# A change to a kernel

A Trainium2 kernel in Tile for eight cores. Each change is traced through the code before it is run; then its result is given, and at the end why.

## The inputs

From the reference program:

~~~python
kernel_name = 'mk_recurrent_d2_jaxref_r8_0ba7a1'
~~~

The reference program's inputs, by name, type and shape, before any split over the cores:

~~~text
L0_attn_x: bfloat16 [4, 256, 512]
L0_attn_wq: bfloat16 [512, 512]
L0_attn_wk: bfloat16 [512, 512]
L0_attn_wv: bfloat16 [512, 512]
L0_attn_wo: bfloat16 [512, 512]
L0_ffn_gate_w: bfloat16 [8, 512]
L0_ffn_gate_b: bfloat16 [8]
L0_ffn_expert_w: bfloat16 [8, 512, 512]
L0_ffn_expert_b: bfloat16 [8, 512]
L1_attn_w_qkv: bfloat16 [768, 512]
L1_attn_b_qkv: bfloat16 [768]
L1_attn_w_dense: bfloat16 [512, 512]
L1_attn_b_dense: bfloat16 [512]
L1_ffn_router_w: bfloat16 [4, 512]
L1_ffn_A: bfloat16 [4, 16, 512]
L1_ffn_B: bfloat16 [4, 512, 16]
~~~

## The kernel

This version passes the check below.

~~~python
import numpy as np
import ml_dtypes
import concourse.bass as bass
from concourse import mybir
from concourse.libnrt import (
    PhysicalAddress,
    get_dma_mask_from_physical,
    logical_to_physical_core_id,
)
F32 = mybir.dt.float32
BF = mybir.dt.bfloat16
H = mybir.dt.float16
U32 = mybir.dt.uint32
ALU = mybir.AluOpType
ACTF = mybir.ActivationFunctionType
AX = mybir.AxisListType
NEG = -1.0e30
EPS = 1e-5
def input_shard_spec():
    return {
        "L0_attn_x": (("core_a", "core_b"), None, None),
        "L0_attn_wq": ("hbm", None),
        "L0_attn_wk": ("hbm", None),
        "L0_attn_wv": ("hbm", None),
        "L1_attn_w_qkv": ("hbm", None),
        "L1_attn_b_qkv": ("hbm",),
    }
def _tables():
    p = np.arange(128)
    th = np.arange(256).astype(np.float32)
    inv = (1.0 / np.float32(1e6) ** (np.arange(0, 16, 2, dtype=np.float32) / np.float32(16))).astype(np.float32)
    fr = (th[:, None] * inv[None, :]).astype(np.float32)
    emb = np.concatenate([fr, fr], -1)
    c1, s1 = np.cos(emb), np.sin(emb)
    s1 = np.concatenate([-s1[:, :8], s1[:, 8:]], -1)
    c0, s0 = np.cos(th), np.sin(th)
    tab = np.zeros((128, 80), np.float32)
    for b in range(2):
        r = p + 128 * b
        tab[:, 3 * b], tab[:, 3 * b + 1], tab[:, 3 * b + 2] = c0[r], s0[r], -s0[r]
        tab[:, 16 + 16 * b : 32 + 16 * b] = c1[r]
        tab[:, 48 + 16 * b : 64 + 16 * b] = s1[r]
    cst = np.zeros((128, 520), np.float32)
    cst[:, 0:128] = np.eye(128)
    cst[:, 256:384] = np.where(p[None, :] > p[:, None], NEG, 0)
    cst[:, 384:512] = np.where(p[:, None] > p[None, :], NEG, 0)
    cst[:, 512:520] = np.arange(8)[None, :]
    return tab, cst.astype(ml_dtypes.bfloat16)
def _pair_target(arm):
    me = arm.logical
    rank = me % 8
    dst = me - rank + (rank ^ 1)
    ps, pd = _phys(arm, me), _phys(arm, dst)
    return PhysicalAddress.from_phys(pd), get_dma_mask_from_physical(ps, pd)
def _phys(arm, logical):
    return logical_to_physical_core_id(logical, arm.node_id_4, trn_type="TRN2")
def _to_zero(arm, rank):
    me = arm.logical - arm.logical % 8 + rank
    ps, pd = _phys(arm, me), _phys(arm, arm.logical - arm.logical % 8)
    return PhysicalAddress.from_phys(pd), get_dma_mask_from_physical(ps, pd)
def kernel(tc, ins, outs):
    nc = tc.nc
    v, s, g, te, sy = nc.vector, nc.scalar, nc.gpsimd, nc.tensor, nc.sync
    tab_np, cst_np = _tables()
    tab_d = nc.inline_tensor(tab_np, name="tab_d")
    cst_d = nc.inline_tensor(cst_np, name="cst_d")
    idh_d = nc.inline_tensor(np.eye(128, dtype=np.float16), name="idh_d")
    x = ins["L0_attn_x"]
    out = outs[0]
    groups = [list(range(8))]
    ENG = mybir.EngineType
    with (
        tc.sbuf_pool(name="one", bufs=1) as one,
        tc.sbuf_pool(name="wk", bufs=2) as wk,
        tc.psum_pool(name="psA", bufs=6) as psA,
        tc.psum_pool(name="psB", bufs=1) as psB,
        tc.psum_pool(name="psY", bufs=1) as psY,
    ):
        xt = [one.tile([128, 512], BF, name=f"x{b}") for b in range(2)]
        sy.dma_start(out=xt[0][:], in_=x[0, 0:128, :])
        s.dma_start(out=xt[1][:], in_=x[0, 128:256, :])
        cst = one.tile([128, 520], BF, name="cst")
        idh = one.tile([128, 128], H, name="idh")
        sy.dma_start(out=idh[:], in_=idh_d[:, :])
        warm = one.tile([128, 1], F32, name="warm")
        g.memset(warm[:], 0.0)
        s.activation(warm[:], warm[:], ACTF.Tanh)
        tab = one.tile([128, 80], F32, name="tab")
        s.dma_start(out=tab[:], in_=tab_d[:, :])
        s.dma_start(out=cst[:], in_=cst_d[:, :])
        def wT(name, src, rows):
            t = one.tile([128, 4, rows], BF, name=name)
            sy.dma_start_transpose(out=t[:], in_=src)
            return t
        def wN(name, src):
            n = src.shape[0] // 128
            t = one.tile([128, n, 512], BF, name=name)
            sy.dma_start(out=t[:], in_=src.rearrange("(o p) c -> p o c", p=128))
            return t
        gw = one.tile([12, 512], BF, name="gw")
        gb = one.tile([128, 8], BF, name="gb")
        eb = one.tile([8, 512], BF, name="eb")
        bq = one.tile([1, 384], BF, name="bq")
        bd = one.tile([1, 512], BF, name="bd")
        bn = one.tile([128, 4, 4, 16], BF, name="bn")
        an = one.tile([64, 512], BF, name="an")
        s.dma_start(out=gw[0:8, :], in_=ins["L0_ffn_gate_w"][:, :])
        s.dma_start(out=gw[8:12, :], in_=ins["L1_ffn_router_w"][:, :])
        s.dma_start(out=gb[:], in_=ins["L0_ffn_gate_b"][:].unsqueeze(0).to_broadcast([128, 8]))
        half = s.partition_id() % 2
        xo_ = one.tile([128, 512], BF, name="xown")
        s.dma_start(out=xo_[:], in_=x[0, bass.ds(half * 128, 128), :])
        wkT = wT("wkT", ins["L0_attn_wk"][:, :], 256)
        wqT = wT("wqT", ins["L0_attn_wq"][:, :], 256)
        wvT = wT("wvT", ins["L0_attn_wv"][:, :], 256)
        ewT = []
        for e in range(8):
            ewT.append(wT(f"ewT{e}", ins["L0_ffn_expert_w"][e, :, :], 512))
            if e == 0:
                sy.dma_start(out=eb[:], in_=ins["L0_ffn_expert_b"][:, :])
            if e == 2:
                won = wN("won", ins["L0_attn_wo"][:, :])
        wqn = wN("wqn", ins["L1_attn_w_qkv"][:, :])
        sy.dma_start(out=an[:], in_=ins["L1_ffn_A"][:, :, :].flatten_outer_dims())
        sy.dma_start(out=bq[:], in_=ins["L1_attn_b_qkv"][:].unsqueeze(0))
        wdn = wN("wdn", ins["L1_attn_w_dense"][:, :])
        sy.dma_start(out=bd[:], in_=ins["L1_attn_b_dense"][:].unsqueeze(0))
        for e in range(4):
            sy.dma_start(out=bn[:, :, e, :], in_=ins["L1_ffn_B"][e, :, :].rearrange("(o p) r -> p o r", p=128))
        idb = cst[:, 0:128]
        triS2, triS, triT = cst[:, 128:384], cst[:, 256:384], cst[:, 384:512]
        ms = tc.manual_schedule(engines={ENG.PE, ENG.DVE, ENG.Activation, ENG.Pool})
        ms.__enter__()
        onesb = one.tile([128, 128], BF, name="onesb")
        g.memset(onesb[:], 1.0)
        kpads, qpads = [], []
        for i, val in enumerate((-4.0, -16.0)):
            kp = one.tile([128, 2, 16, 32], H, name=f"kp{i}")
            qp = one.tile([128, 2, 16, 32], H, name=f"qp{i}")
            kpads.append(kp)
            qpads.append(qp)
        every = one.tile([128, 8, 512], BF, name="every")
        def pads(i):
            g.memset(kpads[i][:], 0.0)
            g.memset(kpads[i][:, :, :, 16:17], (-4.0, -16.0)[i])
            g.memset(qpads[i][:], 0.0)
        pads(0)
        mhalf = one.tile([128, 1], F32, name="mhalf")
        v.memset(mhalf[:], -0.5)
        def rstd(mv, name):
            rs = one.tile([128, 1], F32, name="rs" + name)
            ve = wk.tile([128, 1], F32, name="ve")
            v.tensor_scalar(ve[:], mv[:, 1:2], EPS, None, op0=ALU.add)
            g.tensor_tensor(rs[:], ve[:], mhalf[:], op=ALU.pow)
            return rs
        def layernorm(src, name):
            st = wk.tile([128, 6], F32, name="st")
            mv = one.tile([128, 2], F32, name="mv" + name)
            v.bn_stats(st[:], src)
            v.bn_aggr(mv[:], st[:])
            return mv, rstd(mv, name)
        def normed(src, mv, rs, name):
            xn = one.tile([128, 512], H, name="xn" + name)
            v.tensor_scalar(xn[:], src, mv[:, 0:1], rs[:], op0=ALU.subtract, op1=ALU.mult)
            return xn
        def transpose4(dst, src, copy):
            ps = psA.tile([128, 4, 128], H, name="psa")
            for c in range(4):
                te.transpose(ps[:, c, :], src[:, c * 128 : (c + 1) * 128], idh[:])
            copy(dst, ps[:])
        def vcopy(d, a):
            v.tensor_copy(d, a)
        def scopy(d, a):
            s.activation(d, a, ACTF.Copy)
        xnT = one.tile([128, 4, 2, 128], H, name="xnT")
        mv_a, rs_a = layernorm(xt[0][:], "00")
        st1 = wk.tile([128, 6], F32, name="st")
        v.bn_stats(st1[:], xt[1][:])
        xn_a = normed(xt[0][:], mv_a, rs_a, "00")
        mv_b = one.tile([128, 2], F32, name="mv01")
        v.bn_aggr(mv_b[:], st1[:])
        rs_b = rstd(mv_b, "01")
        transpose4(xnT[:, :, 0, :], xn_a[:], vcopy)
        xn_b = normed(xt[1][:], mv_b, rs_b, "01")
        transpose4(xnT[:, :, 1, :], xn_b[:], vcopy)
        mv0, rs0 = layernorm(xo_[:], "own")
        va0 = one.tile([128, 2, 16, 17], H, name="va0")
        g.memset(va0[:, :, :, 16:17], 1.0)
        va1 = one.tile([128, 2, 4, 17], H, name="va1")
        g.memset(va1[:, :, :, 16:17], 1.0)
        iota8 = one.tile([128, 8], F32, name="iota8")
        g.tensor_copy(iota8[:], cst[:, 512:520])
        pads(1)
        g.memset(every[:], 0.0)
        def proj(w):
            pp = []
            for b in range(2):
                ps = psA.tile([128, 256], F32, name="psa")
                for c in range(4):
                    te.matmul(ps[:], lhsT=xnT[:, c, b, :], rhs=w[:, c, :], start=c == 0, stop=c == 3)
                pp.append(ps)
            return pp
        def rope0(pp, pad, between):
            aa = []
            for b in range(2):
                a = wk.tile([128, 16, 8, 2], F32, name="ra")
                s.activation(a[:], pp[b][:].rearrange("p (h n t) -> p h n t", n=8, t=2), ACTF.Copy, scale=tab[:, 3 * b : 3 * b + 1])
                aa.append(a)
            for b in range(2):
                pv = pp[b][:].rearrange("p (h n t) -> p h n t", n=8, t=2)
                o = pad[:, b, :, 0:16].rearrange("p h (n t) -> p h n t", t=2)
                a = aa[b]
                v.scalar_tensor_tensor(o[:, :, :, 0], pv[:, :, :, 1], tab[:, 3 * b + 2 : 3 * b + 3], a[:, :, :, 0], op0=ALU.mult, op1=ALU.add)
                between()
                v.scalar_tensor_tensor(o[:, :, :, 1], pv[:, :, :, 0], tab[:, 3 * b + 1 : 3 * b + 2], a[:, :, :, 1], op0=ALU.mult, op1=ALU.add)
                between()
        def flip(ps, pad, x):
            for cc in range(2):
                for b in range(2):
                    c = 2 * x + cc
                    te.transpose(ps[:, cc, b, :], pad[:, b, 4 * c : 4 * c + 4, :].rearrange("p h r -> p (h r)"), idh[:])
        def make_T(pad, name, scale):
            t = one.tile([128, 4, 2, 128], H, name=name)
            pp = []
            for x in range(2):
                ps = psA.tile([128, 2, 2, 128], H, name="psa")
                flip(ps, pad, x)
                pp.append(ps)
            v.tensor_scalar(t[:, 0:2, :, :], pp[0][:], scale, None, op0=ALU.mult)
            s.activation(t[:, 2:4, :, :], pp[1][:], ACTF.Copy, scale=scale)
            return t
        gT = one.tile([128, 4, 12], BF, name="gT")
        xTo = one.tile([128, 4, 128], BF, name="xTo")
        def top(lg):
            m8 = wk.tile([128, 8], F32, name="m8")
            i8 = wk.tile([128, 8], U32, name="i8")
            f8 = wk.tile([128, 8], F32, name="f8")
            v.max(m8[:], lg)
            yield
            v.max_index(i8[:], m8[:], lg)
            yield
            v.tensor_copy(f8[:], i8[:])
            yield
            tops.append((m8, f8))
        tops = []
        oh = one.tile([128, 8], BF, name="oh")
        psls = []
        def gate_steps():
            psl = psls[0]
            t8 = wk.tile([128, 8], F32, name="t8")
            v.tensor_scalar(t8[:], psl[:, 1, :], mv0[:, 0:1], None, op0=ALU.mult)
            yield
            lg = wk.tile([128, 8], F32, name="lg")
            v.tensor_tensor(lg[:], psl[:, 0, :], t8[:], op=ALU.subtract)
            yield
            v.scalar_tensor_tensor(lg[:], lg[:], rs0[:], gb[:], op0=ALU.mult, op1=ALU.add)
            yield
            yield from top(lg[:])
            v.tensor_scalar(oh[:], iota8[:], tops[0][1][:, 0:1], None, op0=ALU.is_equal)
            yield
        gate = gate_steps()
        def gstep():
            next(gate, 0)
        psk = proj(wkT)
        psg = psB.tile([128, 4, 12], BF, name="psb")
        for c in range(4):
            te.transpose(psg[:, c, :], gw[:, c * 128 : (c + 1) * 128], cst[0:12, 0:12])
        scopy(gT[:], psg[:])
        psx = psB.tile([128, 4, 128], BF, name="psb")
        for c in range(4):
            te.transpose(psx[:, c, :], xo_[:, c * 128 : (c + 1) * 128], idb)
        rope0(psk, kpads[0], lambda: None)
        scopy(xTo[:], psx[:])
        psq = proj(wqT)
        psl = psB.tile([128, 2, 8], F32, name="psb")
        psls.append(psl)
        for c in range(4):
            te.matmul(psl[:, 1, :], lhsT=onesb[:], rhs=gT[:, c, 0:8], start=c == 0, stop=c == 3)
        for c in range(4):
            te.matmul(psl[:, 0, :], lhsT=xTo[:, c, :], rhs=gT[:, c, 0:8], start=c == 0, stop=c == 3, skip_group_check=True)
        rope0(psq, qpads[0], gstep)
        kT0 = make_T(kpads[0], "kT0", 1.0)
        gstep()
        qT0 = make_T(qpads[0], "qT0", 0.25)
        psv = proj(wvT)
        for b in range(2):
            scopy(va0[:, b, :, 0:16], psv[b][:].rearrange("p (h d) -> p h d", d=16))
        for _ in range(8):
            gstep()
        rows = [slice(32 * i, 32 * i + 32) for i in range(4)]
        class attention:
            def __init__(self, name, kT, qT, qpad, scale, va_of):
                self.kT, self.qT, self.qpad, self.scale, self.va = kT, qT, qpad, scale, va_of
                self.ctx = one.tile([128, 2, 256], H, name="ctx" + name)
                self.ctxT = one.tile([128, 2, 2, 128], H, name="ctxT" + name)
                self.qTm = one.tile([128, 4, 2, 128], H, name="qTm" + name)
                self.p0, self.p1 = [None] * 4, {}
            def quad(self):
                return [psA.tile([128, 2, 2, 128], F32, name="psa") for _ in range(4)]
            def mask(self, ps, tri, part):
                for gg in range(4):
                    d = ps[gg][:].rearrange("p a b k -> p (a b) k") if part is None else ps[gg][:, :, part, :]
                    te.matmul(d, lhsT=idb, rhs=tri.unsqueeze(1).to_broadcast([128, d.shape[1], 128]), start=True, stop=False, skip_group_check=True)
            def s_b0(self):
                ps = self.quad()
                self.mask(ps, triS, None)
                for c in range(4):
                    for gg in range(4):
                        te.matmul(ps[gg][:, c // 2, c % 2, :], lhsT=self.qT[rows[gg], c, 0, :], rhs=self.kT[rows[gg], c, 0, :], start=False, stop=True, skip_group_check=True)
                qp = self.qpad[:, 0, :, 16].rearrange("p (c g) -> p c g", g=4)
                for gg in range(4):
                    v.tensor_reduce(qp[:, :, gg], ps[gg][:].rearrange("p a b k -> p (a b) k"), axis=AX.X, op=ALU.max)
            def s_b1(self, x):
                ps = self.quad()
                self.mask(ps, triS, 1)
                for cc in range(2):
                    for gg in range(4):
                        te.matmul(ps[gg][:, cc, :, :], lhsT=self.qT[rows[gg], 2 * x + cc, 1, :], rhs=self.kT[rows[gg], 2 * x + cc, :, :], start=False, stop=True, skip_group_check=True)
                qp = self.qpad[:, 1, 8 * x : 8 * x + 8, 16].rearrange("p (c g) -> p c g", g=4)
                for gg in range(4):
                    v.tensor_reduce(qp[:, :, gg], ps[gg][:].rearrange("p c b k -> p c (b k)"), axis=AX.X, op=ALU.max)
            def m_t(self, b, c0, c1):
                pm = psB.tile([128, c1 - c0, 128], H, name="psb")
                for c in range(c0, c1):
                    te.transpose(pm[:, c - c0, :], self.qpad[:, b, 4 * c : 4 * c + 4, :].rearrange("p h r -> p (h r)"), idh[:])
                s.activation(self.qTm[:, c0:c1, b, :], pm[:], ACTF.Copy, scale=self.scale)
            def t_b0(self):
                ps = self.quad()
                self.mask(ps, triT, None)
                for c in range(4):
                    for gg in range(4):
                        te.matmul(ps[gg][:, c // 2, c % 2, :], lhsT=self.kT[rows[gg], c, 0, :], rhs=self.qTm[rows[gg], c, 0, :], start=False, stop=True, skip_group_check=True)
                for gg in range(4):
                    pt = wk.tile([128, 4, 128], H, name=f"p0{gg}")
                    s.activation(pt[:], ps[gg][:].rearrange("p a b k -> p (a b) k"), ACTF.Exp)
                    self.p0[gg] = pt
            def t_b1(self, x):
                ps = self.quad()
                self.mask(ps, triT, 1)
                for cc in range(2):
                    for kb in range(2):
                        for gg in range(4):
                            te.matmul(ps[gg][:, cc, kb, :], lhsT=self.kT[rows[gg], 2 * x + cc, kb, :], rhs=self.qTm[rows[gg], 2 * x + cc, 1, :], start=False, stop=True, skip_group_check=True)
                for gg in range(4):
                    pt = wk.tile([128, 2, 2, 128], H, name=f"p1{gg}")
                    s.activation(pt[:], ps[gg][:], ACTF.Exp)
                    self.p1[x, gg] = pt
            def norm(self, po, b, h0, n):
                rec = wk.tile([128, 16], F32, name="rec")
                v.reciprocal(rec[:, 0:n], po[:, 0:n, 16])
                v.tensor_tensor(self.ctx[:, b, 16 * h0 : 16 * (h0 + n)].rearrange("p (h d) -> p h d", d=16), po[:, 0:n, 0:16], rec[:, 0:n].unsqueeze(2).to_broadcast([128, n, 16]), op=ALU.mult)
            def pv_b0(self):
                po = psA.tile([128, 16, 17], F32, name="psa")
                for gg in range(4):
                    for c in range(4):
                        te.matmul(po[:, 4 * c + gg, :], lhsT=self.p0[gg][:, c, :], rhs=self.va(0, 4 * c + gg), start=True, stop=True, skip_group_check=True)
                self.norm(po, 0, 0, 16)
            def pv_b1(self, x):
                po = psA.tile([128, 8, 17], F32, name="psa")
                for gg in range(4):
                    for cc in range(2):
                        hl = 4 * cc + gg
                        for kb in range(2):
                            te.matmul(po[:, hl, :], lhsT=self.p1[x, gg][:, cc, kb, :], rhs=self.va(kb, 8 * x + hl), start=kb == 0, stop=kb == 1, skip_group_check=True)
                self.norm(po, 1, 8 * x, 8)
            def ctx_t(self, b):
                pc = psB.tile([128, 2, 128], H, name="psb")
                for x in range(2):
                    te.transpose(pc[:, x, :], self.ctx[:, b, x * 128 : (x + 1) * 128], idh[:])
                scopy(self.ctxT[:, b, :, :], pc[:])
            def run(self, f):
                self.s_b0()
                f(0)
                self.s_b1(0)
                self.m_t(0, 0, 4)
                self.t_b0()
                f(1)
                self.s_b1(1)
                f(2)
                self.m_t(1, 0, 2)
                self.t_b1(0)
                self.pv_b0()
                f(3)
                self.m_t(1, 2, 4)
                self.t_b1(1)
                f(4)
                self.pv_b1(0)
                self.ctx_t(0)
                f(5)
                self.pv_b1(1)
                f(6)
                self.ctx_t(1)
                return self.ctxT
        dg = one.tile([128, 8, 128], BF, name="dg")
        for eng, lo in ((v, 0), (g, 4)):
            eng.tensor_tensor(dg[:, lo : lo + 4, :], idb.unsqueeze(1).to_broadcast([128, 4, 128]), oh[:, lo : lo + 4].unsqueeze(2).to_broadcast([128, 4, 128]), op=ALU.mult)
        ohT = one.tile([8, 128], BF, name="ohT")
        ohB = one.tile([128, 8, 128], H, name="ohB")
        xe = one.tile([128, 8, 4, 128], H, name="xe")
        psy = psY.tile([128, 512], F32, name="psy")
        hg = g.partition_id() % 2
        def moe_steps():
            pso = psB.tile([8, 128], BF, name="psb")
            te.transpose(pso[:], oh[:], idb)
            scopy(ohT[:], pso[:])
            for i in range(2):
                psd = psB.tile([128, 4, 128], F32, name="psb")
                te.matmul(psd[:], lhsT=onesb[:], rhs=dg[:, 4 * i : 4 * i + 4, :], start=True, stop=True)
                scopy(ohB[:, 4 * i : 4 * i + 4, :], psd[:])
                for e in range(4 * i, 4 * i + 4):
                    g.tensor_tensor(xe[:, e, :, :].unsqueeze(2), xnT[:, :, bass.ds(hg, 1), :], ohB[:, e, :].unsqueeze(1).unsqueeze(1).to_broadcast([128, 4, 1, 128]), op=ALU.mult)
                yield
            te.matmul(psy[:], lhsT=ohT[:], rhs=eb[:], start=True, stop=False)
            for e in range(8):
                for c in range(4):
                    te.matmul(psy[:], lhsT=xe[:, e, c, :], rhs=ewT[e][:, c, :], start=False, stop=(e == 7 and c == 3))
                    yield
        def flipw(dst, src, n, cc):
            ps = psA.tile([128, n, 128], BF, name="psa")
            for ob in range(n):
                te.transpose(ps[:, ob, :], src[:, ob, cc * 128 : (cc + 1) * 128], idb)
            scopy(dst[:, cc, :], ps[:].rearrange("p n o -> p (n o)"))
        woT = one.tile([128, 4, 512], BF, name="woT")
        wqkvT = one.tile([128, 4, 384], BF, name="wqkvT")
        wdT = one.tile([128, 4, 512], BF, name="wdT")
        aT = one.tile([128, 4, 64], BF, name="aT")
        bT = one.tile([64, 512], BF, name="bT")
        moe = moe_steps()
        def fill(n):
            for _ in range(n):
                if next(moe, 0) == 0:
                    break
        def fill0(i):
            fill((2, 3, 5, 5, 5, 4, 3)[i])
        cT0 = attention("0", kT0, qT0, qpads[0], 0.25, lambda b, h: va0[:, b, h, :]).run(fill0)
        def silu_u(ps, name):
            th = wk.tile([128, 512], F32, name="th")
            s.activation(th[:], ps, ACTF.Tanh, scale=0.5)
            u = wk.tile([128, 512], F32, name="u")
            v.scalar_tensor_tensor(u[:], th[:], 1.0, ps, op0=ALU.add, op1=ALU.mult)
            return u
        cF = [one.tile([128, 4, 128], H, name=f"cF{i}") for i in range(2)]
        xF = one.tile([128, 2, 4, 128], H, name="xF")
        g.tensor_copy(every[0:1, 0, 0:1], ewT[7][0:1, 0, 0:1])
        cc_cm = tc.collective(replica_groups=groups, shared_outs=[cF[0][:], cF[1][:], xF[:], every[:]], sems=4)
        coll = cc_cm.__enter__()
        def swap(k, dst_of, src_of, own_src_of):
            sem = coll.sems[k]
            for arm in tc.SwitchCoreId([ENG.Pool], n=512):
                pa, mask = _pair_target(arm)
                h = (arm.logical % 8) & 1
                coll.remote_dma(dst_of(h), src_of(1 - h), remote_sem=sem, pid=pa.pnc, routing_id=pa.rid, dma_engine_mask=mask)
                g.tensor_copy(dst_of(h), own_src_of(h))
                coll.wait_inc(sem, bin(mask).count("1"), acquire=[dst_of(1 - h)])
        swap(0, lambda h: cF[0][:, 2 * h : 2 * h + 2, :], lambda b: cT0[:, b, :, :], lambda b: cT0[:, b, :, :])
        for cc in range(4):
            flipw(woT, won, 4, cc)
            fill(2)
        fill(40)
        u0 = silu_u(psy[:], "0")
        pss = psA.tile([128, 512], F32, name="psa")
        for c in range(4):
            te.matmul(pss[:], lhsT=cF[0][:, c, :], rhs=woT[:, c, :], start=c == 0, stop=c == 3)
        def gated(u, pss_ap, xin, xout):
            w = wk.tile([128, 512], F32, name="w")
            v.scalar_tensor_tensor(w[:], u[:], 0.5, pss_ap, op0=ALU.mult, op1=ALU.mult)
            v.tensor_tensor(xout, w[:], xin, op=ALU.add)
        x1 = one.tile([128, 512], F32, name="x1")
        gated(u0, pss[:], xo_[:], x1[:])
        mv1, rs1 = layernorm(x1[:], "1")
        xn1 = normed(x1[:], mv1, rs1, "1")
        for cc in range(4):
            flipw(wqkvT, wqn, 3, cc)
        xn1T = one.tile([128, 4, 128], H, name="xn1T")
        transpose4(xn1T[:], xn1[:], vcopy)
        swap(1, lambda h: xF[:, h, :, :], lambda b: xn1T[:], lambda b: xn1T[:])
        psa_ = psB.tile([128, 4, 64], BF, name="psb")
        for c in range(4):
            te.transpose(psa_[:, c, :], an[:, c * 128 : (c + 1) * 128], cst[0:64, 0:64])
        scopy(aT[:], psa_[:])
        psb_ = psB.tile([64, 512], BF, name="psb")
        for ob in range(4):
            te.transpose(psb_[:, ob * 128 : (ob + 1) * 128], bn[:, ob, :, :].rearrange("p e r -> p (e r)"), idb)
        scopy(bT[:], psb_[:])
        psr = psB.tile([128, 2, 64], F32, name="psb")
        for c in range(4):
            te.matmul(psr[:, 0, :], lhsT=xn1T[:, c, :], rhs=aT[:, c, :], start=c == 0, stop=c == 3)
        for c in range(4):
            te.matmul(psr[:, 1, 0:4], lhsT=xn1T[:, c, :], rhs=gT[:, c, 8:12], start=c == 0, stop=c == 3)
        lg4 = one.tile([128, 8], F32, name="lg4")
        g.memset(lg4[:], -3.0e38)
        v.tensor_copy(lg4[:, 0:4], psr[:, 1, 0:4])
        for _ in top(lg4[:]):
            pass
        m8, f8 = tops[1]
        df = wk.tile([128, 4], F32, name="df")
        v.tensor_tensor(df[:, 0:1], m8[:, 1:2], m8[:, 0:1], op=ALU.subtract)
        s.activation(df[:, 1:2], df[:, 0:1], ACTF.Exp)
        v.tensor_scalar(df[:, 2:3], df[:, 1:2], 1.0, None, op0=ALU.add)
        v.reciprocal(df[:, 3:4], df[:, 2:3])
        g4 = wk.tile([128, 2, 4], F32, name="g4")
        v.tensor_scalar(df[:, 2:3], df[:, 3:4], 4.0, None, op0=ALU.mult)
        v.tensor_scalar(g4[:, 0, :], iota8[:, 0:4], f8[:, 1:2], df[:, 1:2], op0=ALU.is_equal, op1=ALU.mult)
        v.scalar_tensor_tensor(g4[:, 1, :], iota8[:, 0:4], f8[:, 0:1], g4[:, 0, :], op0=ALU.is_equal, op1=ALU.add)
        v.tensor_scalar(g4[:, 0, :], g4[:, 1, :], df[:, 2:3], None, op0=ALU.mult)
        mid = wk.tile([128, 4, 16], BF, name="mid")
        v.tensor_tensor(mid[:], psr[:, 0, :].rearrange("p (e r) -> p e r", e=4), g4[:, 0, :].unsqueeze(2).to_broadcast([128, 4, 16]), op=ALU.mult)
        midT = wk.tile([64, 128], BF, name="midT")
        def lora_steps():
            psm = psB.tile([64, 128], BF, name="psb")
            te.transpose(psm[:], mid[:].rearrange("p e r -> p (e r)"), idb)
            v.tensor_copy(midT[:], psm[:])
            yield
            te.matmul(psd1[:], lhsT=midT[:], rhs=bT[:], start=True, stop=True)
            yield
        for cc in range(4):
            flipw(wdT, wdn, 4, cc)
        psd1 = psY.tile([128, 512], F32, name="psy")
        pq = []
        for b in range(2):
            ps = psA.tile([128, 4, 6, 16], F32, name="psa")
            pf = ps[:].rearrange("p k m d -> p (k m d)")
            for c in range(4):
                te.matmul(pf, lhsT=xF[:, b, c, :], rhs=wqkvT[:, c, :], start=c == 0, stop=False)
            te.matmul(pf, lhsT=onesb[0:1, :], rhs=bq[:], start=False, stop=True)
            pq.append(ps)
        for b in range(2):
            ps = pq[b]
            c16, s16 = tab[:, 16 + 16 * b : 32 + 16 * b], tab[:, 48 + 16 * b : 64 + 16 * b]
            def bc(a, n):
                return a.unsqueeze(1).unsqueeze(1).to_broadcast([128, 4, 5, n])
            t1 = wk.tile([128, 4, 5, 16], H, name="r1")
            t2 = wk.tile([128, 4, 5, 16], H, name="r2")
            v.tensor_tensor(t1[:], ps[:, :, 0:5, :], bc(c16, 16), op=ALU.mult)
            v.tensor_tensor(t2[:, :, :, 0:8], ps[:, :, 0:5, 8:16], bc(s16[:, 0:8], 8), op=ALU.mult)
            v.tensor_tensor(t2[:, :, :, 8:16], ps[:, :, 0:5, 0:8], bc(s16[:, 8:16], 8), op=ALU.mult)
            v.tensor_tensor(qpads[1][:, b, :, :].rearrange("p (k i) d -> p k i d", k=4)[:, :, :, 0:16], t1[:, :, 0:4, :], t2[:, :, 0:4, :], op=ALU.add)
            v.tensor_tensor(
                kpads[1][:, b, :, :].rearrange("p (k i) d -> p k i d", k=4)[:, :, :, 0:16],
                t1[:, :, 4:5, :].to_broadcast([128, 4, 4, 16]), t2[:, :, 4:5, :].to_broadcast([128, 4, 4, 16]), op=ALU.add)
            s.activation(va1[:, b, :, 0:16], ps[:, :, 5, :], ACTF.Copy)
        kT1 = make_T(kpads[1], "kT1", 1.0)
        qT1 = make_T(qpads[1], "qT1", 1.0 / 16)
        lora = lora_steps()
        def fill1(i):
            if 1 < i < 4:
                next(lora, 0)
        cT1 = attention("1", kT1, qT1, qpads[1], 1.0 / 16, lambda b, h: va1[:, b, h // 4, :]).run(fill1)
        swap(2, lambda h: cF[1][:, 2 * h : 2 * h + 2, :], lambda b: cT1[:, b, :, :], lambda b: cT1[:, b, :, :])
        u1 = silu_u(psd1[:], "1")
        pss1 = psA.tile([128, 512], F32, name="psa")
        te.matmul(pss1[:], lhsT=onesb[0:1, :], rhs=bd[:], start=True, stop=False)
        for c in range(4):
            te.matmul(pss1[:], lhsT=cF[1][:, c, :], rhs=wdT[:, c, :], start=False, stop=c == 3)
        xo = one.tile([128, 512], BF, name="xo")
        gated(u1, pss1[:], x1[:], xo[:])
        for arm in tc.SwitchCoreId([ENG.Pool], n=512):
            rank = arm.logical % 8
            if rank == 0:
                g.tensor_copy(every[:, 0, :], xo[:])
                total = sum(bin(_to_zero(arm, r)[1]).count("1") for r in range(1, 8))
                coll.wait_inc(coll.sems[3], total, acquire=[every[:]])
            else:
                pa, mask = _to_zero(arm, rank)
                coll.remote_dma(every[:, rank, :], xo[:], remote_sem=coll.sems[3], pid=pa.pnc, routing_id=pa.rid, dma_engine_mask=mask)
        ms.__exit__(None, None, None)
        cc_cm.__exit__(None, None, None)
        sy.dma_start(out=out[:, :, :].rearrange("b (h p) f -> p (b h) f", p=128), in_=every[:])
~~~

## The check

Each version is built for the chip and then run in the instruction-level simulator with its race detector on. The run must end, and the outputs must be finite and agree with the reference within bounds. A version can fail by a data race, a semaphore race, a deadlock, NaN or inf, wrong values, a read of memory that it has not written, or a refusal by the build. The simulator fills memory that was never written with NaN and refuses most reads of bytes that still belong to an earlier tile. Tile gives a tile its slot at its first write; tiles of one tag take their slots in the order in which the code first writes them, while other ready work may be reordered; a deadlock over slots is found when the kernel is built.

## Change 1, to the kernel above

~~~diff
--- before.py
+++ after.py
@@ -72,13 +72,15 @@
     with (
         tc.sbuf_pool(name="one", bufs=1) as one,
         tc.sbuf_pool(name="wk", bufs=2) as wk,
-        tc.psum_pool(name="psA", bufs=6) as psA,
+        tc.psum_pool(name="psA", bufs=7) as psA,
         tc.psum_pool(name="psB", bufs=1) as psB,
-        tc.psum_pool(name="psY", bufs=1) as psY,
     ):
         xt = [one.tile([128, 512], BF, name=f"x{b}") for b in range(2)]
         sy.dma_start(out=xt[0][:], in_=x[0, 0:128, :])
         s.dma_start(out=xt[1][:], in_=x[0, 128:256, :])
+        half = s.partition_id() % 2
+        xo_ = one.tile([128, 512], BF, name="xown")
+        s.dma_start(out=xo_[:], in_=x[0, bass.ds(half * 128, 128), :])
         cst = one.tile([128, 520], BF, name="cst")
         idh = one.tile([128, 128], H, name="idh")
         sy.dma_start(out=idh[:], in_=idh_d[:, :])
@@ -107,9 +109,6 @@
         s.dma_start(out=gw[0:8, :], in_=ins["L0_ffn_gate_w"][:, :])
         s.dma_start(out=gw[8:12, :], in_=ins["L1_ffn_router_w"][:, :])
         s.dma_start(out=gb[:], in_=ins["L0_ffn_gate_b"][:].unsqueeze(0).to_broadcast([128, 8]))
-        half = s.partition_id() % 2
-        xo_ = one.tile([128, 512], BF, name="xown")
-        s.dma_start(out=xo_[:], in_=x[0, bass.ds(half * 128, 128), :])
         wkT = wT("wkT", ins["L0_attn_wk"][:, :], 256)
         wqT = wT("wqT", ins["L0_attn_wq"][:, :], 256)
         wvT = wT("wvT", ins["L0_attn_wv"][:, :], 256)
@@ -183,52 +182,34 @@
         transpose4(xnT[:, :, 0, :], xn_a[:], vcopy)
         xn_b = normed(xt[1][:], mv_b, rs_b, "01")
         transpose4(xnT[:, :, 1, :], xn_b[:], vcopy)
-        mv0, rs0 = layernorm(xo_[:], "own")
         va0 = one.tile([128, 2, 16, 17], H, name="va0")
         g.memset(va0[:, :, :, 16:17], 1.0)
         va1 = one.tile([128, 2, 4, 17], H, name="va1")
         g.memset(va1[:, :, :, 16:17], 1.0)
         iota8 = one.tile([128, 8], F32, name="iota8")
         g.tensor_copy(iota8[:], cst[:, 512:520])
-        pads(1)
-        g.memset(every[:], 0.0)
-        def proj(w):
-            pp = []
-            for b in range(2):
-                ps = psA.tile([128, 256], F32, name="psa")
-                for c in range(4):
-                    te.matmul(ps[:], lhsT=xnT[:, c, b, :], rhs=w[:, c, :], start=c == 0, stop=c == 3)
-                pp.append(ps)
-            return pp
-        def rope0(pp, pad, between):
-            aa = []
-            for b in range(2):
-                a = wk.tile([128, 16, 8, 2], F32, name="ra")
-                s.activation(a[:], pp[b][:].rearrange("p (h n t) -> p h n t", n=8, t=2), ACTF.Copy, scale=tab[:, 3 * b : 3 * b + 1])
-                aa.append(a)
-            for b in range(2):
-                pv = pp[b][:].rearrange("p (h n t) -> p h n t", n=8, t=2)
-                o = pad[:, b, :, 0:16].rearrange("p h (n t) -> p h n t", t=2)
-                a = aa[b]
-                v.scalar_tensor_tensor(o[:, :, :, 0], pv[:, :, :, 1], tab[:, 3 * b + 2 : 3 * b + 3], a[:, :, :, 0], op0=ALU.mult, op1=ALU.add)
-                between()
-                v.scalar_tensor_tensor(o[:, :, :, 1], pv[:, :, :, 0], tab[:, 3 * b + 1 : 3 * b + 2], a[:, :, :, 1], op0=ALU.mult, op1=ALU.add)
-                between()
-        def flip(ps, pad, x):
-            for cc in range(2):
-                for b in range(2):
-                    c = 2 * x + cc
-                    te.transpose(ps[:, cc, b, :], pad[:, b, 4 * c : 4 * c + 4, :].rearrange("p h r -> p (h r)"), idh[:])
-        def make_T(pad, name, scale):
-            t = one.tile([128, 4, 2, 128], H, name=name)
-            pp = []
-            for x in range(2):
-                ps = psA.tile([128, 2, 2, 128], H, name="psa")
-                flip(ps, pad, x)
-                pp.append(ps)
-            v.tensor_scalar(t[:, 0:2, :, :], pp[0][:], scale, None, op0=ALU.mult)
-            s.activation(t[:, 2:4, :, :], pp[1][:], ACTF.Copy, scale=scale)
-            return t
+        def proj(w, b):
+            ps = psA.tile([128, 256], F32, name="psa")
+            for c in range(4):
+                te.matmul(ps[:], lhsT=xnT[:, c, b, :], rhs=w[:, c, :], start=c == 0, stop=c == 3)
+            return ps
+        def rope0(ps, b, pad, between):
+            pv = ps[:].rearrange("p (h n t) -> p h n t", n=8, t=2)
+            a = wk.tile([128, 16, 8, 2], F32, name="ra")
+            s.activation(a[:], pv, ACTF.Copy, scale=tab[:, 3 * b : 3 * b + 1])
+            o = pad[:, b, :, 0:16].rearrange("p h (n t) -> p h n t", t=2)
+            v.scalar_tensor_tensor(o[:, :, :, 0], pv[:, :, :, 1], tab[:, 3 * b + 2 : 3 * b + 3], a[:, :, :, 0], op0=ALU.mult, op1=ALU.add)
+            between()
+            v.scalar_tensor_tensor(o[:, :, :, 1], pv[:, :, :, 0], tab[:, 3 * b + 1 : 3 * b + 2], a[:, :, :, 1], op0=ALU.mult, op1=ALU.add)
+            between()
+        def turn(dst, pad, b, scale, copy):
+            ps = psA.tile([128, 4, 128], H, name="psa")
+            for c in range(4):
+                te.transpose(ps[:, c, :], pad[:, b, 4 * c : 4 * c + 4, :].rearrange("p h r -> p (h r)"), idh[:])
+            if copy is s:
+                s.activation(dst[:, :, b, :], ps[:], ACTF.Copy, scale=scale)
+            else:
+                v.tensor_scalar(dst[:, :, b, :], ps[:], scale, None, op0=ALU.mult)
         gT = one.tile([128, 4, 12], BF, name="gT")
         xTo = one.tile([128, 4, 128], BF, name="xTo")
         def top(lg):
@@ -244,8 +225,17 @@
             tops.append((m8, f8))
         tops = []
         oh = one.tile([128, 8], BF, name="oh")
+        dg = one.tile([128, 8, 128], BF, name="dg")
         psls = []
         def gate_steps():
+            st = wk.tile([128, 6], F32, name="st")
+            mv0 = one.tile([128, 2], F32, name="mvown")
+            v.bn_stats(st[:], xo_[:])
+            yield
+            v.bn_aggr(mv0[:], st[:])
+            yield
+            rs0 = rstd(mv0, "own")
+            yield
             psl = psls[0]
             t8 = wk.tile([128, 8], F32, name="t8")
             v.tensor_scalar(t8[:], psl[:, 1, :], mv0[:, 0:1], None, op0=ALU.mult)
@@ -257,11 +247,20 @@
             yield
             yield from top(lg[:])
             v.tensor_scalar(oh[:], iota8[:], tops[0][1][:, 0:1], None, op0=ALU.is_equal)
+            g.tensor_tensor(dg[:], idb.unsqueeze(1).to_broadcast([128, 8, 128]), oh[:].unsqueeze(2).to_broadcast([128, 8, 128]), op=ALU.mult)
             yield
         gate = gate_steps()
         def gstep():
             next(gate, 0)
-        psk = proj(wkT)
+        def nop():
+            pass
+        kT0 = one.tile([128, 4, 2, 128], H, name="kT0")
+        qT0 = one.tile([128, 4, 2, 128], H, name="qT0")
+        pk0 = proj(wkT, 0)
+        rope0(pk0, 0, kpads[0], nop)
+        pq0 = proj(wqT, 0)
+        rope0(pq0, 0, qpads[0], gstep)
+        pk1 = proj(wkT, 1)
         psg = psB.tile([128, 4, 12], BF, name="psb")
         for c in range(4):
             te.transpose(psg[:, c, :], gw[:, c * 128 : (c + 1) * 128], cst[0:12, 0:12])
@@ -269,24 +268,22 @@
         psx = psB.tile([128, 4, 128], BF, name="psb")
         for c in range(4):
             te.transpose(psx[:, c, :], xo_[:, c * 128 : (c + 1) * 128], idb)
-        rope0(psk, kpads[0], lambda: None)
         scopy(xTo[:], psx[:])
-        psq = proj(wqT)
+        turn(kT0, kpads[0], 0, 1.0, s)
+        pq1 = proj(wqT, 1)
         psl = psB.tile([128, 2, 8], F32, name="psb")
         psls.append(psl)
         for c in range(4):
             te.matmul(psl[:, 1, :], lhsT=onesb[:], rhs=gT[:, c, 0:8], start=c == 0, stop=c == 3)
         for c in range(4):
             te.matmul(psl[:, 0, :], lhsT=xTo[:, c, :], rhs=gT[:, c, 0:8], start=c == 0, stop=c == 3, skip_group_check=True)
-        rope0(psq, qpads[0], gstep)
-        kT0 = make_T(kpads[0], "kT0", 1.0)
-        gstep()
-        qT0 = make_T(qpads[0], "qT0", 0.25)
-        psv = proj(wvT)
-        for b in range(2):
-            scopy(va0[:, b, :, 0:16], psv[b][:].rearrange("p (h d) -> p h d", d=16))
-        for _ in range(8):
-            gstep()
+        rope0(pk1, 1, kpads[0], gstep)
+        turn(qT0, qpads[0], 0, 0.25, v)
+        rope0(pq1, 1, qpads[0], gstep)
+        def vproj():
+            for b in range(2):
+                ps = proj(wvT, b)
+                scopy(va0[:, b, :, 0:16], ps[:].rearrange("p (h d) -> p h d", d=16))
         rows = [slice(32 * i, 32 * i + 32) for i in range(4)]
         class attention:
             def __init__(self, name, kT, qT, qpad, scale, va_of):
@@ -301,7 +298,7 @@
                 for gg in range(4):
                     d = ps[gg][:].rearrange("p a b k -> p (a b) k") if part is None else ps[gg][:, :, part, :]
                     te.matmul(d, lhsT=idb, rhs=tri.unsqueeze(1).to_broadcast([128, d.shape[1], 128]), start=True, stop=False, skip_group_check=True)
-            def s_b0(self):
+            def s_b0(self, f):
                 ps = self.quad()
                 self.mask(ps, triS, None)
                 for c in range(4):
@@ -310,6 +307,7 @@
                 qp = self.qpad[:, 0, :, 16].rearrange("p (c g) -> p c g", g=4)
                 for gg in range(4):
                     v.tensor_reduce(qp[:, :, gg], ps[gg][:].rearrange("p a b k -> p (a b) k"), axis=AX.X, op=ALU.max)
+                    f(0)
             def s_b1(self, x):
                 ps = self.quad()
                 self.mask(ps, triS, 1)
@@ -368,36 +366,34 @@
                 for x in range(2):
                     te.transpose(pc[:, x, :], self.ctx[:, b, x * 128 : (x + 1) * 128], idh[:])
                 scopy(self.ctxT[:, b, :, :], pc[:])
-            def run(self, f):
-                self.s_b0()
-                f(0)
+            def run(self, f, mid, scale):
+                self.s_b0(f)
+                mid()
                 self.s_b1(0)
+                f(1)
                 self.m_t(0, 0, 4)
                 self.t_b0()
-                f(1)
+                f(2)
                 self.s_b1(1)
-                f(2)
+                f(3)
                 self.m_t(1, 0, 2)
                 self.t_b1(0)
                 self.pv_b0()
-                f(3)
+                f(4)
                 self.m_t(1, 2, 4)
                 self.t_b1(1)
-                f(4)
+                f(5)
                 self.pv_b1(0)
                 self.ctx_t(0)
-                f(5)
+                f(6)
                 self.pv_b1(1)
-                f(6)
+                f(7)
                 self.ctx_t(1)
                 return self.ctxT
-        dg = one.tile([128, 8, 128], BF, name="dg")
-        for eng, lo in ((v, 0), (g, 4)):
-            eng.tensor_tensor(dg[:, lo : lo + 4, :], idb.unsqueeze(1).to_broadcast([128, 4, 128]), oh[:, lo : lo + 4].unsqueeze(2).to_broadcast([128, 4, 128]), op=ALU.mult)
         ohT = one.tile([8, 128], BF, name="ohT")
         ohB = one.tile([128, 8, 128], H, name="ohB")
         xe = one.tile([128, 8, 4, 128], H, name="xe")
-        psy = psY.tile([128, 512], F32, name="psy")
+        psy = psA.tile([128, 512], F32, name="psa")
         hg = g.partition_id() % 2
         def moe_steps():
             pso = psB.tile([8, 128], BF, name="psb")
@@ -431,8 +427,16 @@
                 if next(moe, 0) == 0:
                     break
         def fill0(i):
-            fill((2, 3, 5, 5, 5, 4, 3)[i])
-        cT0 = attention("0", kT0, qT0, qpads[0], 0.25, lambda b, h: va0[:, b, h, :]).run(fill0)
+            if i == 0:
+                gstep()
+                gstep()
+            else:
+                fill((0, 3, 4, 5, 6, 5, 4, 3)[i])
+        def mid0():
+            turn(kT0, kpads[0], 1, 1.0, s)
+            turn(qT0, qpads[0], 1, 0.25, s)
+            vproj()
+        cT0 = attention("0", kT0, qT0, qpads[0], 0.25, lambda b, h: va0[:, b, h, :]).run(fill0, mid0, 0.25)
         def silu_u(ps, name):
             th = wk.tile([128, 512], F32, name="th")
             s.activation(th[:], ps, ACTF.Tanh, scale=0.5)
@@ -441,6 +445,7 @@
             return u
         cF = [one.tile([128, 4, 128], H, name=f"cF{i}") for i in range(2)]
         xF = one.tile([128, 2, 4, 128], H, name="xF")
+        pads(1)
         g.tensor_copy(every[0:1, 0, 0:1], ewT[7][0:1, 0, 0:1])
         cc_cm = tc.collective(replica_groups=groups, shared_outs=[cF[0][:], cF[1][:], xF[:], every[:]], sems=4)
         coll = cc_cm.__enter__()
@@ -471,17 +476,24 @@
         xn1 = normed(x1[:], mv1, rs1, "1")
         for cc in range(4):
             flipw(wqkvT, wqn, 3, cc)
+        psa_ = psB.tile([128, 4, 64], BF, name="psb")
+        for c in range(4):
+            te.transpose(psa_[:, c, :], an[:, c * 128 : (c + 1) * 128], cst[0:64, 0:64])
+        scopy(aT[:], psa_[:])
+        psb_ = psA.tile([64, 512], BF, name="psa")
+        for ob in range(4):
+            te.transpose(psb_[:, ob * 128 : (ob + 1) * 128], bn[:, ob, :, :].rearrange("p e r -> p (e r)"), idb)
+        scopy(bT[:], psb_[:])
+        for cc in range(4):
+            flipw(wdT, wdn, 4, cc)
+        pq = []
+        for b in range(2):
+            ps = psA.tile([128, 4, 6, 16], F32, name="psa")
+            te.matmul(ps[:].rearrange("p k m d -> p (k m d)"), lhsT=onesb[0:1, :], rhs=bq[:], start=True, stop=False)
+            pq.append(ps)
         xn1T = one.tile([128, 4, 128], H, name="xn1T")
         transpose4(xn1T[:], xn1[:], vcopy)
         swap(1, lambda h: xF[:, h, :, :], lambda b: xn1T[:], lambda b: xn1T[:])
-        psa_ = psB.tile([128, 4, 64], BF, name="psb")
-        for c in range(4):
-            te.transpose(psa_[:, c, :], an[:, c * 128 : (c + 1) * 128], cst[0:64, 0:64])
-        scopy(aT[:], psa_[:])
-        psb_ = psB.tile([64, 512], BF, name="psb")
-        for ob in range(4):
-            te.transpose(psb_[:, ob * 128 : (ob + 1) * 128], bn[:, ob, :, :].rearrange("p e r -> p (e r)"), idb)
-        scopy(bT[:], psb_[:])
         psr = psB.tile([128, 2, 64], F32, name="psb")
         for c in range(4):
             te.matmul(psr[:, 0, :], lhsT=xn1T[:, c, :], rhs=aT[:, c, :], start=c == 0, stop=c == 3)
@@ -509,22 +521,18 @@
         def lora_steps():
             psm = psB.tile([64, 128], BF, name="psb")
             te.transpose(psm[:], mid[:].rearrange("p e r -> p (e r)"), idb)
-            v.tensor_copy(midT[:], psm[:])
+            scopy(midT[:], psm[:])
             yield
             te.matmul(psd1[:], lhsT=midT[:], rhs=bT[:], start=True, stop=True)
             yield
-        for cc in range(4):
-            flipw(wdT, wdn, 4, cc)
-        psd1 = psY.tile([128, 512], F32, name="psy")
-        pq = []
+        psd1 = psA.tile([128, 512], F32, name="psa")
+        kT1 = one.tile([128, 4, 2, 128], H, name="kT1")
+        qT1 = one.tile([128, 4, 2, 128], H, name="qT1")
         for b in range(2):
-            ps = psA.tile([128, 4, 6, 16], F32, name="psa")
-            pf = ps[:].rearrange("p k m d -> p (k m d)")
+            pf = pq[b][:].rearrange("p k m d -> p (k m d)")
             for c in range(4):
-                te.matmul(pf, lhsT=xF[:, b, c, :], rhs=wqkvT[:, c, :], start=c == 0, stop=False)
-            te.matmul(pf, lhsT=onesb[0:1, :], rhs=bq[:], start=False, stop=True)
-            pq.append(ps)
-        for b in range(2):
+                te.matmul(pf, lhsT=xF[:, b, c, :], rhs=wqkvT[:, c, :], start=False, stop=c == 3)
+        def rope1(b):
             ps = pq[b]
             c16, s16 = tab[:, 16 + 16 * b : 32 + 16 * b], tab[:, 48 + 16 * b : 64 + 16 * b]
             def bc(a, n):
@@ -534,18 +542,23 @@
             v.tensor_tensor(t1[:], ps[:, :, 0:5, :], bc(c16, 16), op=ALU.mult)
             v.tensor_tensor(t2[:, :, :, 0:8], ps[:, :, 0:5, 8:16], bc(s16[:, 0:8], 8), op=ALU.mult)
             v.tensor_tensor(t2[:, :, :, 8:16], ps[:, :, 0:5, 0:8], bc(s16[:, 8:16], 8), op=ALU.mult)
-            v.tensor_tensor(qpads[1][:, b, :, :].rearrange("p (k i) d -> p k i d", k=4)[:, :, :, 0:16], t1[:, :, 0:4, :], t2[:, :, 0:4, :], op=ALU.add)
-            v.tensor_tensor(
+            g.tensor_tensor(
                 kpads[1][:, b, :, :].rearrange("p (k i) d -> p k i d", k=4)[:, :, :, 0:16],
                 t1[:, :, 4:5, :].to_broadcast([128, 4, 4, 16]), t2[:, :, 4:5, :].to_broadcast([128, 4, 4, 16]), op=ALU.add)
+            v.tensor_tensor(qpads[1][:, b, :, :].rearrange("p (k i) d -> p k i d", k=4)[:, :, :, 0:16], t1[:, :, 0:4, :], t2[:, :, 0:4, :], op=ALU.add)
             s.activation(va1[:, b, :, 0:16], ps[:, :, 5, :], ACTF.Copy)
-        kT1 = make_T(kpads[1], "kT1", 1.0)
-        qT1 = make_T(qpads[1], "qT1", 1.0 / 16)
+        rope1(0)
+        turn(qT1, qpads[1], 0, 1.0 / 16, s)
+        turn(kT1, kpads[1], 0, 1.0, s)
+        rope1(1)
+        def mid1():
+            turn(qT1, qpads[1], 1, 1.0 / 16, s)
+            turn(kT1, kpads[1], 1, 1.0, s)
         lora = lora_steps()
         def fill1(i):
-            if 1 < i < 4:
+            if 0 < i < 3:
                 next(lora, 0)
-        cT1 = attention("1", kT1, qT1, qpads[1], 1.0 / 16, lambda b, h: va1[:, b, h // 4, :]).run(fill1)
+        cT1 = attention("1", kT1, qT1, qpads[1], 1.0 / 16, lambda b, h: va1[:, b, h // 4, :]).run(fill1, mid1, 1.0 / 16)
         swap(2, lambda h: cF[1][:, 2 * h : 2 * h + 2, :], lambda b: cT1[:, b, :, :], lambda b: cT1[:, b, :, :])
         u1 = silu_u(psd1[:], "1")
         pss1 = psA.tile([128, 512], F32, name="psa")
~~~

### Trace

1. The diff, in order.
 - Pools: `psA` grows from 6 to 7 slots and `psY` goes. The total stays at 7 + 1 = 8 banks.
 - The `xown` load moves up the scalar queue.
 - The own-half layernorm moves into `gate_steps`.
 - The early `pads(1)` and `g.memset(every[:], 0.0)` go. `pads(1)` comes back before the collective.
 - `proj`, `rope0` and `make_T` become per-half, with `turn` filling `kT0`, `qT0`, `kT1`, `qT1`.
 - `dg` is built wholly on Pool, inside the gate.
 - `run` takes `mid`, and `s_b0` takes `f`. Fill counts change.
 - `psy` and `psd1` take the tag `psa`. `psb_` moves to `psA`.
 - The QKV bias matmul moves first in its group. The weight flips move before swap 1.
 - `midT` is copied by ScalarE, and the layer-1 key rope is added on Pool.

2. Moved load: `xo_` is written by `s.dma_start(out=xo_[:], ...)` under the same name. Its readers are `v.bn_stats(st[:], xo_[:])`, the `psx` transposes and `gated`, all later in the code. Tile orders them by data dependence.

3. Gate generator: does each value exist when its step runs? The yields are bn_stats 1, bn_aggr 2, rstd 3, t8 4, lg 5, the affine 6, max 7, max_index 8, copy 9, and oh with dg 10. `rope0(pq0, ...)` drives steps 1-2. `rope0(pk1, ...)` drives 3-4, and step 4 reads `psls[0]`, appended just above that call after both matmul groups. `rope0(pq1, ...)` drives 5-6. `s_b0` calls `f(0)` four times with two steps each, which is 8 calls for the remaining 4 steps; spare calls return 0. So `oh` and `dg` are written before `moe_steps` first runs at `f(1)`.

4. `psB` has one slot. Order: `psg`, `psx`, `psl`, then nothing until `m_t` or the moe steps. `psl` is last read in gate step 5, during `rope0(pq1, ...)`. In layer 1, `psa_` is copied out before `psr`, and `psr` is last read for `mid`, before `psm`. Each tile is finished in code order before the next is first written.

5. `psA` slots: could `psy` starve the quads? The third fill of `f(1)` first writes `psy` and holds one slot until `silu_u`. A quad takes 4, leaving two more. In `t_b0` then `s_b1(1)`, two tiles of the second quad wait for Exp reads that precede them in code. Executed in code order, live tiles peak at psy + 4 in attention 0 and psd1 + 4 in attention 1. The middle section holds two `pq` tiles plus one transpose. All are at most 7, so code order is itself a complete schedule and no slot cycle appears.

6. Halves in attention: `turn(kT0, kpads[0], 0, ...)` and `turn(qT0, qpads[0], 0, ...)` precede `s_b0`, which reads half 0 only. `mid0` turns half 1 and fills `va0` before `s_b1(0)`. `s_b0` writes column 16 of half 0 only, so the half-1 query turn still sees 0 there. `s_b1` writes its column 16 after `mid`. Layer 1 has the same order, and its values hold.

7. The moe run: two onehot yields plus 32 matmul yields make 34. Fills 3+4+5+6+5+4+3 give 30, then 8 with the flips, then `fill(40)`. The last matmul, with `stop`, precedes `silu_u(psy[:], "0")`.

8. Bias first: `start=True` on the bias covers all 384 columns and 128 partitions of its own bank. The Trainium skill's PSUM page says later matmuls without `first_mm` add where the bit is set. Other groups opened meanwhile sit in other banks, so the sum is kept.

9. Pool: `g.tensor_tensor(kpads[1]...)` reads `t1` and `t2`, both SBUF, and writes SBUF; the PSUM page's ban on GpSimd does not apply. `dg` also has only SBUF operands. `pads(1)` precedes this write on Pool, and the rope of `qpads[1]` on VectorE depends on it through Tile. The fillers for `lora` run at `fill1(1)` and `fill1(2)`, so `midT` and then `psd1` are written before `u1`.

10. The removed `g.memset(every[:], 0.0)`: who writes `every` now? The body of `pads` names only `kpads` and `qpads`, so the returning `pads(1)` does not replace it. Remaining local writes are `g.tensor_copy(every[0:1, 0, 0:1], ewT[7]...)`, one element on one partition, and inside `if rank == 0:` the copy `every[:, 0, :]`.

11. On rank 0, row 0 comes from `xo` and rows 1 to 7 from the remote DMAs, covered by `coll.wait_inc(coll.sems[3], total, acquire=[every[:]])`. All 8 × 512 elements of each partition are written there.

12. On ranks 1 to 7, the `else` arm sends `xo` to rank 0 through `_to_zero`, so the landing is in rank 0's memory. Take rank 3: its own `every` holds one written element out of 128 × 4096. The last line, `sy.dma_start(out=out[...], in_=every[:])`, stands outside any rank test and runs on all eight cores. Seven cores therefore copy never-written SBUF to their `out`. `every` has its own name in `one`, so these bytes are not an earlier tile's; they hold the NaN fill.

13. Does the check look at those seven outputs? The comparison code is not printed. The stated check asks that outputs be finite, and the removed zeroing served only these ranks, since rank 0 overwrites every row.

14. Weighing: slots, gate order, halves and accumulation all close. The one open fault is certain on every schedule: ranks 1 to 7 store NaN into `out`. It would be met as NaN in an output, or alternatively reported as a read of unwritten memory. A pass remains possible if only rank 0's output counts. The forecast is a failure by NaN.

Verdict before the run: it produces NaN or inf (chance of passing: 30 in 100).

### Result

The version read memory that it had not written, or went out of bounds.

~~~text
concourse.bass_interp.WorkerFailure: Worker process crashed during simulation: 7 (exit code 1), 8 (exit code 1)
Worker 7 raised RuntimeError: Attempt to read data for sbuf tensor every_177 (id: 39) accessed memory that's partially uninitialized
(The other workers' errors are in this exception's `raised`, and on stderr.)
~~~

## Trying a fix

Steps 10 and 12 found this fault. `every_177` is `every`, partially uninitialized because the `g.memset` that filled it was removed; worker 7 is the printed reader, and worker 8 also crashed. A repair by one memset on every core must fill it before the marker copy and the collective's remote writes.

~~~diff
--- before.py
+++ after.py
@@ -447,4 +447,5 @@
         xF = one.tile([128, 2, 4, 128], H, name="xF")
         pads(1)
+        g.memset(every[:], 0.0)
         g.tensor_copy(every[0:1, 0, 0:1], ewT[7][0:1, 0, 0:1])
         cc_cm = tc.collective(replica_groups=groups, shared_outs=[cF[0][:], cF[1][:], xF[:], every[:]], sems=4)
~~~

The memset writes all 8 × 512 columns on 128 partitions on every core, before `tc.collective` opens, so the store outside the rank test reads written bytes. It follows the relocated `pads(1)` and adds no tile or slot. The build already accepted the slot order. What remains is a wrong value or race on rank 0 that the crash hid; the trace's deciding steps 6, 8 and 11 argue against one. Chance of passing: 90 in 100.

The patched version passed the check.

The run confirms that zeroing `every` cures the unwritten read and that no second fault shows; the patched version was not run on a chip. "must fill it before the marker copy" is too strict: a memset between that copy and `tc.collective` would fill `every` as well. One removed line returns, now on Pool just before the collective; the old place behind `iota8` would also cover the store. The rest of the change stays.

## Why change 1 failed

The rule is the simulator's refusal to read memory never written, given under the check and in the message. The deleted `g.memset(every[:], 0.0)` protected the final store on ranks 1 to 7 in the kernel above; rank 0 never needed it.

On a chip (not run) seven cores would store whatever SBUF held. Whether anyone uses their `out` is not printed. In the passing version it holds zeros and, at one place, an expert weight, so no real result either.

The trace in hindsight. The cause was reached: steps 10 and 12 decided it. The symptom ranked first was wrong. Step 14 says the fault "would be met as NaN in an output, or alternatively reported as a read of unwritten memory"; the simulator refused the read itself, so the alternative was the true one. That also disposes of step 13's doubt about which outputs are compared, and of step 14's "A pass remains possible if only rank 0's output counts": the run stopped before any comparison could matter. Step 3 misplaces one line: it has `psls[0]` appended "after both matmul groups", but `psls.append(psl)` stands before them. The append and both groups still precede `rope0(pk1, ...)`, so the step's conclusion is not touched. The recounts hold: 10 gate steps, 34 moe yields, 30 from the fills of attention 0, 4096 elements per partition. Step 5, on slots, is borne out by the build, and step 8, on the bias-first groups, in the simulator, since the patched version keeps those lines and passed.

To carry over. When a change drops a memset of a buffer that one rank fills completely, list the writers on each other rank before any read of that buffer outside the rank test, a store from it included.
